# A change to a kernel

A Trainium2 kernel in raw Bass. Each change is traced through the code before it is run; then its result is given, and at the end why.

## The inputs

From the reference program:

~~~python
kernel_name = 'mk_lm_tower_d2_tok_ids256_r4_55a10f'
~~~

The reference program's inputs, by name, type and shape:

~~~text
x: int32 [8, 1024]
L0_tok_emb1: float32 [128, 64]
L0_tok_emb2: float32 [128, 64]
L0_tok_W: float32 [64, 128]
L0_tok_b: float32 [64]
L0_ffn_W1: float32 [64, 256]
L0_ffn_b1: float32 [256]
L0_ffn_Wg: float32 [256, 8]
L0_ffn_bg: float32 [8]
L0_ffn_Wd: float32 [8, 256, 64]
L0_ffn_bd: float32 [8, 64]
L1_attn_w1: float32 [128, 64]
L1_attn_b1: float32 [128]
L1_attn_wd: float32 [128, 1, 5]
L1_attn_bd: float32 [128]
L1_attn_gamma: float32 [128]
L1_attn_beta: float32 [128]
L1_attn_rmean: float32 [128]
L1_attn_rvar: float32 [128]
L1_attn_A: float32 [128]
L1_attn_Bm: float32 [128, 8]
L1_attn_Cm: float32 [128, 8]
L1_attn_Dv: float32 [128]
L1_attn_w2: float32 [64, 128]
L1_attn_b2: float32 [64]
L1_ffn_Wr: float32 [64, 64]
L1_ffn_br: float32 [64]
L1_ffn_W1: float32 [64, 64, 128]
L1_ffn_b1: float32 [64, 128]
L1_ffn_W2: float32 [64, 128, 64]
L1_ffn_b2: float32 [64, 64]
~~~

## The kernel

This version passes the check below. Parts that the changes do not touch are left out, as marked.

~~~python
from contextlib import ExitStack
import concourse.bass as bass
from concourse import mybir
ALU = mybir.AluOpType
ACT = mybir.ActivationFunctionType
AX = mybir.AxisListType.X
F32 = mybir.dt.float32
BF16 = mybir.dt.bfloat16
F16 = mybir.dt.float16
I32 = mybir.dt.int32
U32 = mybir.dt.uint32
P = 128
D = 64
SEQS, SEQ = 8, 1024
T = SEQ // P
HALVES = 2
TH = SEQS * T // HALVES
VOCAB = 128
HID = 256
CH = HID // P
E8 = 8
TAPS = 5
STATE = 8
EX = 64
HID2 = 128
TOP = 2
LN_EPS = 1e-5
BN_EPS = 1e-5
BLOCKS = TH * P * TOP // P + EX
GROUP = 4
GROUPS = BLOCKS // GROUP
IN_RANGE = "an expert is a count of 1 to 64 first blocks at or before a block, less one"
RING = 4
SLOTS = BLOCKS * P
W65 = D + 1
PARTS = 3
EX_BITS = 6
STAGE_E = 16
RSQRT_SEED = 0x5F3759DF
RSQRT_FIT = (1.87634855, -1.25160037, 0.37525265)
def lm_tower(nc, a, out):
    ctx = ExitStack()
    with ctx:
        def sb(name, shape, dt=F32):
            return ctx.enter_context(nc.sbuf_tensor(name, shape, dt))
        def sem(name):
            return ctx.enter_context(nc.semaphore(name))
        idx_dram = nc.dram_tensor("idx_dram", [2, SEQS * SEQ], BF16)
        xs_dram = [nc.dram_tensor(f"xs_dram{h}", [SLOTS, 2 * D], F16) for h in range(HALVES)]
        ys_dram = [nc.dram_tensor(f"ys_dram{h}", [SLOTS, D], F32) for h in range(HALVES)]
# ... lines 51 to 56 left out
        ffn_bd = sb("ffn_bd", [T * E8, T, D])
        ssm_w1t = sb("ssm_w1t", [P, PARTS, P], BF16)
        ssm_col = sb("ssm_col", [P, 8])
        ssm_taps = sb("ssm_taps", [P, TAPS])
        ssm_bc = sb("ssm_bc", [P, 2, STATE])
        ssm_bn = sb("ssm_bn", [P, 6])
        ssm_w2bc = sb("ssm_w2bc", [P, D])
        ssm_w2d = sb("ssm_w2d", [P, D])
        ssm_b2 = sb("ssm_b2", [P, D])
        moe_wr = sb("moe_wr", [P, PARTS, EX], BF16)
        moe_br = sb("moe_br", [P, EX])
        moe_w1 = sb("moe_w1", [P, PARTS, EX, HID2], BF16)
        moe_b1 = sb("moe_b1", [HID2, EX])
        moe_w2 = sb("moe_w2", [HID2, EX, D])
        ident = sb("ident", [P, P])
        ident16 = sb("ident16", [P, P], F16)
        before = sb("before", [P, P], BF16)
        ones = sb("ones", [P, P], BF16)
        iota_p = sb("iota_p", [P, 1])
        iota_e = sb("iota_e", [P, EX])
        rank_e8 = sb("rank_e8", [P, E8])
        idx_all = sb("idx_all", [P, 2, TH * P], BF16)
        idx_row = idx_all[:, :, 0:2 * SEQ]
        h_all = sb("h_all", [P, HALVES * TH, D])
        xn_all = sb("xn_all", [P, HALVES * TH, 2 * D], F16)
        top_val = sb("top_val", [P, HALVES * TH, TOP])
        top_idx = sb("top_idx", [P, HALVES * TH, TOP])
        hots = sb("hots", [P, 2, 2, SEQ], BF16)
        hot = [hots[:, s, :, :] for s in range(2)]
# ... lines 86 to 94 left out
        ering = sb("ering", [P, 4, 512])
# ... lines 96 to 110 left out
        def early(rows_, cols, dt=F32):
            v = gst[0:rows_, used[0] // (EX * (TH + 1) // 2), used[0] % (EX * (TH + 1) // 2):][:, 0:cols]
            used[0] += cols
            return v if dt == F32 else v.bitcast(dt)
# ... lines 115 to 117 left out
        table = early(VOCAB, 2 * D).rearrange("p (k d) -> p k d", k=2)
        ids = early(SEQS * T, P, I32)
        used[0] = EX * (TH + 1) // 2
        ids_i = early(SEQS * T, 2 * P, I32).rearrange("p (k n) -> p k n", k=2)
        ids_f = early(SEQS * T, 3 * P).rearrange("p (k n) -> p k n", k=3)
        ids_b = early(SEQS * T, P, BF16).rearrange("p (k n) -> p k n", k=2)
        ffn_w1f = ering[:, 0, 0:HID]
        moe_wrf = ering[:, 1, 0:EX]
        ssm_w1f = ering[:, 2, 0:P]
        moe_b1r = ering[0:EX, 3, 0:HID2]
        moe_w1f = h_all[:, TH:, :].rearrange("p t d -> p (t d)")[:, 0:STAGE_E * HID2]
        yconv = [ht[:, s, 0, :] for s in range(2)]
        ysilu = [ht[:, s, 1, :] for s in range(2)]
        pick = [ht[:, k, 0, :].bitcast(BF16).rearrange("p (t e) -> p t e", e=EX) for k in range(TOP)]
        cnt = up[:, :, :].rearrange("p a b -> p (a b)").rearrange("p (e t) -> p e t", e=EX)
        cum = gst[:, :, :].rearrange("p a b -> p (a b)").rearrange("p (e t) -> p e t", e=EX)
        place = up[:, :, :].rearrange("p a b -> p (a b)")[:, 0:TH * EX].rearrange("p (t e) -> p t e", e=EX)
        prod = gst[:, :, :].rearrange("p a b -> p (a b)")[:, 0:TH * EX].rearrange("p (t e) -> p t e", e=EX)
        nb = gate[:, 0:5, :, :].rearrange("p k t e -> p k (t e)")
        nb_i = gate[:, 6, :, :].rearrange("p t e -> p (t e)").bitcast(I32)
        eb = sb("eb", [P, 1])
        slot_f = gate[:, 5, :, :].rearrange("p t e -> p (t e)").rearrange("p (k t) -> p k t", t=TH)
        slot_i = gate[:, 0:3, :, :].rearrange("p a t e -> p a (t e)").bitcast(I32).rearrange("p a (k t) -> p a k t", t=TH)
        x_rows = [sb(f"x_rows{k}", [P, TOP, TH], I32) for k in range(HALVES)]
        y_rows = [sb(f"y_rows{k}", [P, TOP, TH], I32) for k in range(HALVES)]
        expert = [sb(f"expert{k}", [1, BLOCKS], I32) for k in range(HALVES)]
        gates = sb("gates", [P, HALVES * TH, 3])
        xbt = ering[:, 0:2, :].rearrange("p a n -> p (a n)").bitcast(F16).rearrange("p (u n) -> p u n", u=RING)
        hbt = [ht[:, u // 2, 1, u % 2 * GROUP * P:(u % 2 + 1) * GROUP * P] for u in range(RING)]
# ... lines 147 to 151 left out
        wide = [ctx.enter_context(nc.psum_tensor(f"wide{i}", [P, 512], F32)) for i in range(4)]
        trp = [ctx.enter_context(nc.psum_tensor(f"trp{i}", [P, 512], F32)) for i in range(2)]
        outp = [ctx.enter_context(nc.psum_tensor(f"outp{i}", [P, 512], F32)) for i in range(2)]
# ... lines 155 to 158 left out
        consts = sem("consts")
# ... lines 160 to 165 left out
        setup_t = sem("setup_t")
        setup_c = sem("setup_c")
# ... lines 168 to 173 left out
        LN = ("attention", "experts8", "ssm", "router")
# ... lines 175 to 189 left out
        picks_ready, place_mm, cnt_mm, cnt_ready = sem("picks_ready"), sem("place_mm"), sem("cnt_mm"), sem("cnt_ready")
        eb_ready, expert_mm, expert_ready, rows_ready = sem("eb_ready"), sem("expert_mm"), sem("expert_ready"), sem("rows_ready")
        gdiff_ready, gexp_done = sem("gdiff_ready"), sem("gexp_done")
        scattered = [sem(f"scattered{k}") for k in range(HALVES)]
        gathered = [sem(f"gathered{k}") for k in range(HALVES * TH // T)]
        xbt_loaded = [sem(f"xbt_loaded{u}") for u in range(RING)]
        yb_stored = [sem(f"yb_stored{u}") for u in range(RING)]
        hb_mm, hb_ready = sem("hb_mm"), sem("hb_ready")
        yb_mm, yb_ready = sem("yb_mm"), sem("yb_ready")
        w1_loaded, w1_split, b2_loaded, split_step = sem("w1_loaded"), sem("w1_split"), sem("b2_loaded"), sem("split_step")
        out_ready, out_stored = sem("out_ready"), sem("out_stored")
        N_SETUP_LOADS = 27
        TURNED = (3, 2, 2, 2)
        SJ = 2 * T
        LAST = SEQS - 1
        HALF = T // 2
        UNIT_LOOPS = SEQS // 2 - 1
        def row(v):
            return v.rearrange("(a n) -> a n", a=1)
        def bcast_rows(v, n):
            return row(v).to_broadcast([n, v.shape[0]])
        class Group:
            def __init__(self, i, n):
                self.i, self.n = i, n
            def __add__(self, k):
                return self.n + k if self.i is None else 2 * self.i + (self.n + k)
            def count(self, per, k):
                return self.n * per + k if self.i is None else self.i * (2 * per) + (self.n * per + k)
            def of_parity(self):
                return self.n // 2 + 1 if self.i is None else self.i + (self.n // 2 + 1)
            def tiles(self):
                return slice(self.n * T, (self.n + 1) * T) if self.i is None else bass.ds(self.i * (2 * T) + self.n * T, T)
            def before(self):
                return Group(self.i, self.n - 1)
            def after(self):
                return Group(self.i, self.n + 1)
        def parity(g):
            return g.n % 2
        def turn_bank(k):
            return k % 2
        SSM_AT = 7
        ZEROS = SLOTS * D // P // (TH * D)
        class Batch:
            def __init__(self, i, n):
                self.i, self.n = i, n
            def __add__(self, k):
                return self.n + k if self.i is None else RING * self.i + (self.n + k)
            def place(self):
                return self.n % RING
            def landed(self, half):
                turns = half * GROUPS // RING + self.n // RING + 1
                return 16 * turns if self.i is None else 16 * self.i + 16 * turns
            def at(self, per=1):
                return (slice(self.n * per, (self.n + 1) * per) if self.i is None else
                        bass.ds(self.i * (RING * per) + self.n * per, per))
        def experts(eng, half, g):
            return nc.values_load_multi_w_load_instructions(
                expert[half][0:1, g.at(GROUP)], engines=[eng.engine], min_val=0, max_val=EX - 1,
                skip_runtime_bounds_check_because=IN_RANGE)[1]
        def pipeline(eng, *steps):
            ahead = len(steps) - 1
            for n in range(-ahead, 0):
                for k, f in enumerate(steps):
                    if n + ahead - k >= 0:
                        f(Batch(None, n + ahead - k))
            rounds = (GROUPS - ahead) // RING
            with eng.Fori(0, rounds) as i:
                for n in range(RING):
                    for k, f in enumerate(steps):
                        f(Batch(i, n + ahead - k))
            for n in range(RING * rounds, GROUPS):
                for k, f in enumerate(steps):
                    if n + ahead - k < GROUPS:
                        f(Batch(None, n + ahead - k))
        def alone(eng):
            eng.sem_inc(waits_passed, 1)
        block = ctx.enter_context(nc.Block())
        @block.sync
        def _(sp):
            sp.dma_start(ids[:, :], a["x"].rearrange("b (t p) -> (b t) p", p=P)).then_inc(ids_loaded, 16)
            loads = [
                (emb[:, 0:D], a["L0_tok_emb1"]), (emb[:, D:2 * D], a["L0_tok_emb2"]),
                (tok_w[:, :], a["L0_tok_W"]), (tok_b[:, :], bcast_rows(a["L0_tok_b"], P)),
                (ffn_w1f[0:D, :], a["L0_ffn_W1"]), (ffn_w1f[D:P, :], a["L0_ffn_W1"]), (ffn_bg[:, :], bcast_rows(a["L0_ffn_bg"], P)),
                (ssm_w1[:, 0:D], a["L1_attn_w1"]), (ssm_w1[:, D:2 * D], a["L1_attn_w1"]), (ssm_w2[:, :], a["L1_attn_w2"]),
                (ssm_b2[:, :], bcast_rows(a["L1_attn_b2"], P)),
                (ssm_taps[:, :], a["L1_attn_wd"].rearrange("e a k -> e (a k)")),
                (ssm_bc[:, 0, :], a["L1_attn_Bm"]), (ssm_bc[:, 1, :], a["L1_attn_Cm"]),
                (moe_wrf[0:D, :], a["L1_ffn_Wr"]), (moe_wrf[D:P, :], a["L1_ffn_Wr"]), (moe_b1r, a["L1_ffn_b1"]), (moe_br[:, :], bcast_rows(a["L1_ffn_br"], P)),
                (ffn_wg[:, :, :], a["L0_ffn_Wg"].rearrange("(c p) e -> p c e", p=P)),
            ]
            for i, name in enumerate(("b1", "bd", "gamma", "beta", "rmean", "rvar", "A", "Dv")):
                loads.append((ssm_col[:, i:i + 1], a["L1_attn_" + name].rearrange("(p a) -> p a", a=1)))
            assert len(loads) == N_SETUP_LOADS
            for dst, src in loads:
                sp.dma_start(dst, src).then_inc(w_loaded, 16)
            for c in range(CH):
                sp.dma_start(ffn_b1[:, c:c + 1], a["L0_ffn_b1"].rearrange("(c p a) -> c p a", p=P, a=1)[c]).then_inc(bd_loaded, 16)
# ... lines 288 to 295 left out
            def load_idx(n):
                sp.dma_start(idx_row[:, :, n % 2 * SEQ:(n % 2 + 1) * SEQ],
                             idx_dram[:, n * SEQ:(n + 1) * SEQ].rearrange("(a k) n -> a k n", a=1).to_broadcast([P, 2, SEQ])
                             ).then_inc(idx_loaded[n % 2], 16)
            def next_idx(n):
                sp.wait_ge(hot_ready, n - 1)
                load_idx(n)
# ... lines 303 to 312 left out
            for c in range(EX // STAGE_E):
# ... lines 314 to 316 left out
                for k in range(2):
                    sp.dma_start(moe_w1f[k * D:(k + 1) * D, :].rearrange("p (e n) -> p e n", n=HID2), w).then_inc(w1_loaded, 16)
                if c < 2:
                    next_idx(c + 2)
# ... lines 321 to 323 left out
            sp.dma_start(moe_b2.rearrange("p e d -> p (e d)"),
                         bcast_rows(a["L1_ffn_b2"].rearrange("e d -> (e d)"), P)).then_inc(b2_loaded, 16)
            for half in range(HALVES):
                src = xs_dram[half][:, :].rearrange("(g r) d -> g r d", r=GROUP * P)
# ... lines 328 to 331 left out
                def load(g):
                    sp.dma_start(xbt[:, g.place(), :], src[g.at()].rearrange("a r d -> (a r) d"),
                                 transpose=True).then_inc(xbt_loaded[g.place()], 16)
                def refill(g):
                    sp.wait_ge(hb_mm, g + (half * GROUPS + 1 - RING))
                    load(g)
                def store(g):
                    sp.wait_ge(yb_ready, g + (half * GROUPS + 3))
                    sp.dma_start(dst[g.at()].rearrange("a p n -> p (a n)"),
                                 yb[:, g.place(), :, :].rearrange("p j d -> p (j d)")).then_inc(yb_stored[g.place()], 16)
# ... lines 342 to 354 left out
            for g in range(SEQS):
                sp.wait_ge(out_ready, g + 1)
                sp.dma_start(out_v[g], h_all[:, g * T:(g + 1) * T, :]).then_inc(out_stored, 16)
            sp.wait_ge(zero_stored, 16 * HALVES * per)
            sp.wait_ge(out_stored, 16 * SEQS)
        @block.gpsimd
        def _(pool):
            pool.memset(ident[:, :], 0.0).then_inc(consts, 1)
            pool.memset(before[:, :], 1.0).then_inc(consts, 1)
            pool.memset(ones[:, :], 1.0).then_inc(consts, 1)
            pool.wait_ge(consts, 3)
            pool.affine_select(out=ident[:, :], in_=ident[:, :], compare_op=ALU.not_equal, fill=1.0,
                               base=0, pattern=[[-1, P]], channel_multiplier=1).then_inc(consts, 1)
            pool.affine_select(out=before[:, :], in_=before[:, :], compare_op=ALU.is_gt, fill=0.0,
                               base=0, pattern=[[1, P]], channel_multiplier=-1).then_inc(consts, 1)
            pool.iota(iota_p[:, :], [[0, 1]], base=0, channel_multiplier=1,
                      allow_small_or_imprecise_dtypes=True).then_inc(consts, 1)
            pool.iota(iota_e[:, :], [[1, EX]], base=0, channel_multiplier=0,
                      allow_small_or_imprecise_dtypes=True).then_inc(consts, 1)
            pool.iota(rank_e8[:, :], [[-1, E8]], base=E8, channel_multiplier=0,
                      allow_small_or_imprecise_dtypes=True).then_inc(consts, 1)
            pool.wait_ge(consts, 8)
            pool.tensor_copy(ident16[:, :], ident[:, :]).then_inc(consts, 1)
            pool.wait_ge(bn_var, 2)
            pool.tensor_tensor(ssm_bn[:, 5:6], ssm_bn[:, 4:5], ssm_bn[:, 3:4], ALU.pow).then_inc(bn_rstd, 1)
            at = 0
            for c in range(EX // STAGE_E):
                pool.wait_ge(w1_loaded, 32 * (c + 1))
                for part in range(PARTS):
                    dst = moe_w1[:, part, c * STAGE_E:(c + 1) * STAGE_E, :].rearrange("p e n -> p (e n)")
                    pool.tensor_copy(dst, moe_w1f).then_inc(split_step, 1)
                    at += 1
                    pool.wait_ge(split_step, at)
                    if part < PARTS - 1:
                        pool.tensor_tensor(moe_w1f, moe_w1f, dst, ALU.subtract).then_inc(split_step, 1)
                        at += 1
                        pool.wait_ge(split_step, at)
                pool.sem_inc(w1_split, 1)
            for half in range(HALVES):
                pool.wait_ge(rows_ready, 2 * half + 1)
                pool.wait_ge(xn_saved, SEQS // HALVES * (half + 1))
                if half == 0:
                    pool.wait_ge(zero_stored, 16 * HALVES * (SLOTS * D // P // (TH * D)))
                for t in range(TH):
                    for k in range(TOP):
                        pool.indirect_dma_start(
                            out=xs_dram[half][:, :],
                            out_offset=bass.IndirectOffsetOnAxis(ap=x_rows[half][:, k, t:t + 1], axis=0),
                            in_=xn_all[:, half * TH + t, :], in_offset=None).then_inc(scattered[half], 16)
            for half in range(HALVES):
                if half == 0:
                    pool.wait_ge(scattered[1], 16 * TOP * TH)
                pool.wait_ge(rows_ready, 2 * half + 2)
                for u in range(RING):
                    pool.wait_ge(yb_stored[u], 16 * (half + 1) * GROUPS // RING + 16)
                for t in range(TH):
                    for k in range(TOP):
                        pool.indirect_dma_start(
                            out=yg[half][:, k, t, :], out_offset=None, in_=ys_dram[half][:, :],
                            in_offset=bass.IndirectOffsetOnAxis(ap=y_rows[half][:, k, t:t + 1], axis=0)
                        ).then_inc(gathered[(half * TH + t) // T], 16)
        @block.scalar
        def _(act):
            act.wait_ge(setup_t, 5)
            act.activation(emb_t[:, :], trp[0][:, 0:P], ACT.Copy).then_inc(setup_c, 1)
            act.activation(tok_wt[:, :], trp[0][:, P:P + D], ACT.Copy).then_inc(setup_c, 1)
            act.activation(ssm_w1f, trp[0][:, 2 * P:3 * P], ACT.Copy).then_inc(setup_c, 1)
            act.activation(moe_b1[:, :], trp[0][:, 3 * P:3 * P + EX], ACT.Copy).then_inc(setup_c, 1)
            act.wait_ge(w_loaded, 16 * N_SETUP_LOADS)
            act.activation(ssm_bn[:, 2:3], ssm_col[:, 6:7], ACT.Exp).then_inc(decay_ready, 1)
            def evacuate(q, stage):
                s = parity(q)
                for k in range(TURNED[stage]):
                    act.wait_ge(tr_ready[stage], q.count(TURNED[stage], k + 1))
                    if stage == 0:
                        dst, src = (xt, xt_high, xt_low)[k][s][:, :], trp[turn_bank(k)][:, :].bitcast(F16)
                    else:
                        dst, src = xt[s][:, k * 512:(k + 1) * 512], trp[turn_bank(k)][:, :].bitcast(F16)[:, 0:512]
                    act.activation(dst, src, ACT.Copy).then_inc(xt_ready[stage], 1)
            def tanh(q):
                s = parity(q)
                act.wait_ge(tok_mm, q + 1)
                act.activation(h[s][:, :, :].rearrange("p t d -> p (t d)"), outp[s][:, :], ACT.Tanh).then_inc(tanh_done, 1)
            def exponentials(q, first, last, earlier=True):
                for i in range(first, last):
                    act.wait_ge(s_ready, q.count(SJ, i + 1))
                    if i >= 4 or earlier:
                        act.wait_ge(pv_done, q.count(SJ, i - 3))
                    act.activation(ering[:, i % 4, :], wide[i % 4][:, :], ACT.Exp, scale=D ** -0.5).then_inc(exp_done, 1)
            def gelu(q):
                for g in range(2):
                    for c in range(CH):
                        b = g * 2 + c
                        act.wait_ge(h_ready, q.count(4, b + 1))
                        act.activation(ht[:, parity(q), c, g * 512:(g + 1) * 512], wide[b][:, :], ACT.Gelu,
                                       bias=ffn_b1[:, c:c + 1]).then_inc(gelu_done, 1)
            def gate_exp(q):
                s = parity(q)
                act.wait_ge(fd_ready, q + 1)
                act.activation(fe[s][:, :, :], fd[s][:, :, :], ACT.Exp).then_inc(fexp_done, 1)
            def selection(q):
                s = parity(q)
                act.wait_ge(selt_mm, q + 1)
                act.activation(selt[s][:, :], outp[s][0:T * E8, 64:64 + P], ACT.Copy).then_inc(selt_done, 1)
            def silu1(q):
                for g in range(2):
                    act.wait_ge(u_ready, q.count(2, g + 1))
                    act.activation(up[:, parity(q), pad + g * 512:pad + (g + 1) * 512], trp[g][:, :], ACT.Silu,
                                   bias=ssm_col[:, 0:1]).then_inc(silu1_done, 1)
            def silu2(q):
                s = parity(q)
                act.wait_ge(conv_done, q + 1)
                act.activation(ysilu[s], yconv[s], ACT.Silu, bias=ssm_bn[:, 1:2], scale=ssm_bn[:, 0:1]).then_inc(silu2_done, 1)
            def save_rows(q):
                act.activation(xn_all[:, q.tiles(), :], xs[parity(q)][:, :, 1:3, :].rearrange("p t k d -> p t (k d)"),
                               ACT.Copy).then_inc(xn_saved, 1)
            def unit(q, front=True, back=True, pre=True):
                prev = q.before()
                if front:
                    evacuate(q, 0)
                    exponentials(q, 0, SSM_AT + 3, earlier=back)
                if back:
                    evacuate(prev, 2)
                if front:
                    exponentials(q, SSM_AT + 3, SSM_AT + 4, earlier=back)
                if back:
                    silu1(prev)
                if front:
                    exponentials(q, SSM_AT + 4, 2 * T, earlier=back)
                if back:
                    silu2(prev)
                if front:
                    evacuate(q, 1)
                    gelu(q)
                if back:
                    evacuate(prev, 3)
                    save_rows(prev)
                if front:
                    gate_exp(q)
                if pre:
                    tanh(q.after())
                if front:
                    selection(q)
            def route(half):
                for k in range(4):
                    act.wait_ge(cnt_mm, 4 * half + k + 1)
                    bank = (trp + outp)[k]
                    act.activation(cnt[:, 16 * k:16 * (k + 1), 1:TH + 1],
                                   bank[:, :].rearrange("p (e t) -> p e t", t=TH), ACT.Copy).then_inc(cnt_ready, 1)
                act.wait_ge(gdiff_ready, half + 1)
                act.activation(gates[:, half * TH:(half + 1) * TH, 2], gates[:, half * TH:(half + 1) * TH, 2],
# ... lines 506 to 508 left out
            tanh(Group(None, 0))
            unit(Group(None, 0), back=False)
            act.wait_ge(zero_stored, 16 * HALVES * ZEROS)
            with act.Fori(0, UNIT_LOOPS) as i:
                unit(Group(i, 1))
                unit(Group(i, 2))
            route(0)
            unit(Group(None, LAST), pre=False)
            unit(Group(None, SEQS), front=False, pre=False)
            route(1)
            for half in range(HALVES):
                def hidden(g):
                    u = g.place()
                    es = experts(act, half, g)
                    act.wait_ge(hb_mm, g + (half * GROUPS + 1))
                    for j, e in enumerate(es):
                        last = act.activation(hbt[u][:, j * P:(j + 1) * P], wide[u][:, j * P:(j + 1) * P], ACT.Relu,
                                              bias=moe_b1[:, bass.ds(e, 1)])
                    last.then_inc(hb_ready, 1)
                pipeline(act, hidden)
        @block.tensor
        def _(pe):
            pe.wait_ge(consts, 9)
            pe.wait_ge(w_loaded, 16 * N_SETUP_LOADS)
            pe.transpose(trp[0][:, 0:P], emb[:, :], ident[:, :]).then_inc(setup_t, 1)
            pe.transpose(trp[0][:, P:P + D], tok_w[:, :], ident[0:D, 0:D]).then_inc(setup_t, 1)
            pe.transpose(trp[0][:, 2 * P:3 * P], ssm_w1[:, :], ident[:, :]).then_inc(setup_t, 1)
            pe.transpose(trp[1][:, 0:D], ssm_w2[:, :], ident[0:D, 0:D]).then_inc(setup_t, 1)
            pe.transpose(trp[0][:, 3 * P:3 * P + EX], moe_b1r, ident[0:EX, 0:EX]).then_inc(setup_t, 1)
            pe.wait_ge(setup_c, 2)
            for k in range(2):
                pe.matmul(outp[k][:, 0:D], emb_t[k * D:(k + 1) * D, :], tok_wt[k * D:(k + 1) * D, :],
                          start=True, stop=True).then_inc(table_mm, 1)
            pe.wait_ge(table_ready, 1)
            pe.wait_ge(setup_c, 4)
            pe.wait_ge(setup_done, 1)
            pe.wait_ge(bd_loaded, 16 * (2 * CH + T))
            def transposes(q, stage, after_ssm=True):
                if stage == 1 and after_ssm:
                    pe.wait_ge(silu1_done, q.count(2, 0))
                for k in range(TURNED[stage]):
                    pe.wait_ge(xn_ready[stage], q.count(TURNED[stage], k + 1))
                    if k == 2:
                        pe.wait_ge(xt_ready[stage], q.count(TURNED[stage], 1))
                    alone(pe)
                    first = (1, 0, 2)[k] if stage == 0 else 1
                    for j in range(T if stage == 0 else HALF):
                        t = j if stage == 0 else k * HALF + j
                        rows_ = xs[parity(q)][:, t, first:first + 2, :].rearrange("p k d -> p (k d)")
                        last = pe.transpose(trp[turn_bank(k)][:, :].bitcast(F16)[:, j * P:(j + 1) * P], rows_, ident16[:, :])
                    last.then_inc(tr_ready[stage], 1)
            def xt_there(q, stage, k=None):
                pe.wait_ge(xt_ready[stage], q.count(TURNED[stage], TURNED[stage] if k is None else k + 1))
            def by_parts(out_, weights, moving, weights_move=False):
                for part in range(PARTS):
                    w = weights(part)
                    last = pe.matmul(out_, moving if weights_move else w, w if weights_move else moving,
                                     start=(part == 0), stop=(part == PARTS - 1))
                return last
            def embedding(q):
                s = parity(q)
                pe.wait_ge(hot_ready, q + 1)
                for t in range(T):
                    for k in range(2):
                        for part in range(3):
                            last = pe.matmul(outp[s][:, t * D:(t + 1) * D], hot[s][:, k, t * P:(t + 1) * P],
                                             table_parts[:, part, k, :], start=(k + part == 0), stop=(k + part == 3))
                last.then_inc(tok_mm, 1)
            def scores(q, i, earlier):
# ... lines 578 to 585 left out
                pe.matmul(wide[i % 4][:, :], xt[s][:, m * P:(m + 1) * P], xt_low[s][:, g * 512:(g + 1) * 512],
                          start=False, stop=True).then_inc(s_ready, 1)
            def weighted(q, i):
                s = parity(q)
# ... lines 590 to 634 left out
            def selection_turned(q):
                s = parity(q)
                pe.wait_ge(selp_ready, q + 1)
                alone(pe)
                pe.transpose(outp[s][0:T * E8, 64:64 + P], selp[s][:, :, :].rearrange("p t e -> p (t e)"), ident[:, :]).then_inc(selt_mm, 1)
            def expert_biases(q):
                s = parity(q)
                pe.wait_ge(selt_done, q + 1)
                pe.matmul(outp[s][:, :], selt[s][:, :], ffn_bd[:, :, :].rearrange("p t d -> p (t d)"),
                          start=True, stop=True).then_inc(bd_ready, 1)
            def ssm_in(q):
                xt_there(q, 2)
                for g in range(2):
                    by_parts(trp[g][:, :], lambda part: ssm_w1t[:, part, :],
                             xt[parity(q)][:, g * 512:(g + 1) * 512]).then_inc(u_ready, 1)
# ... lines 650 to 658 left out
            def router(q):
# ... lines 660 to 666 left out
                last.then_inc(rlog_ready, 1)
            def unit(q, front=True, back=True, pre=True):
                prev = q.before()
                if front:
                    transposes(q, 0)
                    xt_there(q, 0)
                    def beside(i):
                        if back and i == SSM_AT:
                            transposes(prev, 2)
                        if back and i == SSM_AT + 1:
                            ssm_in(prev)
                    attention(q, back, beside)
                elif back:
                    transposes(prev, 2)
                    ssm_in(prev)
                if back:
                    ssm_out(prev)
                if front:
                    hidden_layer(q, back)
                elif back:
                    router(prev)
                if pre:
                    if back:
                        pe.wait_ge(logits_read, prev + 1)
                    embedding(q.after())
                if front:
                    expert_layer(q, range(4, T))
                    selection_turned(q)
                    expert_biases(q)
            def route(half):
                pe.wait_ge(picks_ready, half + 1)
                for k in range(4):
                    for first in range(TOP):
                        last = pe.matmul((trp + outp)[k][:, :], ones[:, :],
                                         pick[first][:, :, 16 * k:16 * (k + 1)].rearrange("p t e -> p e t"),
                                         start=(first == 0), stop=(first == TOP - 1))
                    last.then_inc(cnt_mm, 1)
                for k in range(4):
                    for first in range(TOP):
                        last = pe.matmul(wide[k][:, :], before[:, :],
                                         pick[first][:, 8 * k:8 * (k + 1), :].rearrange("p t e -> p (t e)"),
                                         start=(first == 0), stop=(first == TOP - 1))
                    last.then_inc(place_mm, 1)
                pe.wait_ge(eb_ready, half + 1)
                pe.matmul(outp[0][0:1, 0:BLOCKS], eb[:, :], ident[:, 0:BLOCKS], start=True, stop=True).then_inc(expert_mm, 1)
            embedding(Group(None, 0))
            unit(Group(None, 0), back=False)
            with pe.Fori(0, UNIT_LOOPS) as i:
                unit(Group(i, 1))
                unit(Group(i, 2))
            route(0)
            pe.wait_ge(expert_ready, 1)
            unit(Group(None, LAST), pre=False)
            unit(Group(None, SEQS), front=False, pre=False)
            route(1)
            pe.wait_ge(expert_ready, HALVES)
            pe.wait_ge(moe_loaded, 16)
            pe.wait_ge(w1_split, EX // STAGE_E)
            held = {}
            for half in range(HALVES):
                before_ = half * GROUPS
                def up_projection(g):
                    u = g.place()
                    es = held[u] = experts(pe, half, g)
                    pe.wait_ge(xbt_loaded[u], g.landed(half))
                    for j, e in enumerate(es):
                        last = by_parts(wide[u][:, j * P:(j + 1) * P],
                                        lambda part: moe_w1[:, part, bass.ds(e, 1), :].rearrange("p a n -> p (a n)"),
                                        xbt[:, u, j * P:(j + 1) * P])
                    last.then_inc(hb_mm, 1)
                def between(g):
                    pass
                def down_projection(g):
                    u, o = g.place(), g.n % 2
                    es = experts(pe, half, g) if u < 2 else held[u]
                    pe.wait_ge(hb_ready, g + (before_ + 1))
                    pe.wait_ge(yb_ready, g + (before_ + 1))
                    for j, e in enumerate(es):
                        last = pe.matmul(outp[o][:, j * D:(j + 1) * D], hbt[u][:, j * P:(j + 1) * P],
                                         moe_w2[:, bass.ds(e, 1), :].rearrange("p a n -> p (a n)"), start=True, stop=True)
                    last.then_inc(yb_mm, 1)
                pipeline(pe, up_projection, between, down_projection)
        @block.vector
        def _(dve):
            at = [0]
            base = [None]
            def step(ins):
                at[0] += 1
                ins.then_inc(dve_step, 1)
                dve.wait_ge(dve_step, at[0] if base[0] is None else base[0] + at[0])
            def all_done():
                dve.wait_ge(dve_step, at[0] if base[0] is None else base[0] + at[0])
            def lagging(ins):
                at[0] += 1
                ins.then_inc(dve_step, 1)
                dve.wait_ge(dve_step, at[0] - 1 if base[0] is None else base[0] + (at[0] - 1))
            def halves(op):
                for k in range(2):
                    lagging(op(slice(k * HALF, (k + 1) * HALF)))
# ... lines 766 to 782 left out
            step(dve.tensor_copy(ids_f[:, 0, :], ids_i[:, 0, :]))
            step(dve.tensor_scalar(ids_f[:, 1, :], ids_f[:, 0, :], 0.0, float(VOCAB), ALU.is_lt, ALU.mult))
            step(dve.tensor_tensor(ids_f[:, 2, :], ids_f[:, 0, :], ids_f[:, 1, :], ALU.add))
            step(dve.tensor_scalar(ids_b[:, 0, :], ids_f[:, 2, :], 0.0, float(VOCAB - 1), ALU.max, ALU.min))
            dve.tensor_copy(ids_b[:, 1, :], ids_i[:, 1, :]).then_inc(ids_ready, 1)
            dve.wait_ge(w_loaded, 16 * N_SETUP_LOADS)
            dve.memset(ssm_bn[:, 3:4], -0.5).then_inc(bn_var, 1)
            dve.tensor_scalar(ssm_bn[:, 4:5], ssm_col[:, 5:6], BN_EPS, None, ALU.add).then_inc(bn_var, 1)
            dve.wait_ge(bn_rstd, 1)
            step(dve.tensor_tensor(ssm_bn[:, 0:1], ssm_bn[:, 5:6], ssm_col[:, 2:3], ALU.mult))
            step(dve.tensor_tensor(ssm_bn[:, 4:5], ssm_col[:, 1:2], ssm_col[:, 4:5], ALU.subtract))
            step(dve.tensor_tensor(ssm_bn[:, 4:5], ssm_bn[:, 4:5], ssm_bn[:, 0:1], ALU.mult))
            step(dve.tensor_tensor(ssm_bn[:, 1:2], ssm_bn[:, 4:5], ssm_col[:, 3:4], ALU.add))
            step(dve.tensor_tensor(ssm_bc[:, 0, :], ssm_bc[:, 0, :], ssm_bc[:, 1, :], ALU.mult))
            step(dve.tensor_reduce(ssm_bn[:, 3:4], ssm_bc[:, 0, :], AX, ALU.add))
            dve.wait_ge(setup_t, 5)
            step(dve.tensor_scalar(ssm_w2bc[:, :], trp[1][:, 0:D], ssm_bn[:, 3:4], None, ALU.mult))
            step(dve.tensor_scalar(ssm_w2d[:, :], trp[1][:, 0:D], ssm_col[:, 7:8], None, ALU.mult))
            dve.wait_ge(table_mm, 2)
            step(dve.tensor_copy(table[:, 0, :], outp[0][:, 0:D]))
            step(dve.tensor_tensor(table[:, 1, :], outp[1][:, 0:D], tok_b[:, :], ALU.add))
            for part in range(3):
                step(dve.tensor_copy(table_parts[:, part, :, :], table[:, :, :]))
                if part < 2:
                    step(dve.tensor_tensor(table[:, :, :], table[:, :, :], table_parts[:, part, :, :], ALU.subtract))
            dve.sem_inc(table_ready, 1)
            dve.wait_ge(setup_c, 4)
            for src, parts in ((ffn_w1f, ffn_w1), (ssm_w1f, ssm_w1t), (moe_wrf, moe_wr)):
                for part in range(PARTS):
                    step(dve.tensor_copy(parts[:, part, :], src))
                    if part < PARTS - 1:
                        step(dve.tensor_tensor(src, src, parts[:, part, :], ALU.subtract))
            dve.wait_ge(decay_ready, 1)
            dve.wait_ge(consts, 9)
            dve.sem_inc(setup_done, 2)
            def bc(ap, shape):
                return ap.to_broadcast(shape)
            SH = [P, T, D]
            def layernorm(src, s):
                alone(dve)
                step(dve.tensor_reduce(stat[:, 0, :], src, AX, ALU.add))
                halves(lambda t: dve.scalar_tensor_tensor(xc[:, t, :], bc(stat[:, 0, t].unsqueeze(2), [P, HALF, D]), -1.0 / D,
                                                          src[:, t, :], ALU.mult, ALU.add))
                halves(lambda t: dve.tensor_tensor(xn[s][:, t, 0:D], xc[:, t, :], xc[:, t, :], ALU.mult))
                halves(lambda t: dve.tensor_reduce(stat[:, 1, t], xn[s][:, t, 0:D], AX, ALU.add))
                all_done()
                step(dve.tensor_scalar(stat[:, 1, :], stat[:, 1, :], 1.0 / D, LN_EPS, ALU.mult, ALU.add))
                x, y, t_, v = (stat[:, k, :] for k in (1, 2, 3, 5))
                step(dve.tensor_scalar(y.bitcast(I32), x.bitcast(I32), -0.5, float(RSQRT_SEED), ALU.mult, ALU.add))
                step(dve.tensor_tensor(t_, y, y, ALU.mult))
                step(dve.tensor_tensor(t_, t_, x, ALU.mult))
# ... lines 834 to 861 left out
            G = [P, T, E8]
# ... lines 863 to 881 left out
                def product(t):
                    dve.wait_ge(d_ready, q.count(T, t + 1))
                    return dve.tensor_tensor(dtmp[s][:, t % 2, :, :], wide[t % 4][:, :].rearrange("p (e d) -> p e d", d=D),
                                             bc(selp[s][:, t, :].unsqueeze(2), [P, E8, D]), ALU.mult)
                def total(t):
                    return dve.tensor_reduce(acc[:, t, :], dtmp[s][:, t % 2, :, :].rearrange("p e d -> p d e"), AX, ALU.add)
# ... lines 888 to 895 left out
            def add_experts(q):
                s = parity(q)
                step(dve.tensor_tensor(h[s][:, :, :], h[s][:, :, :], acc[:, :, :], ALU.add))
                dve.wait_ge(bd_ready, q + 1)
                step(dve.tensor_tensor(h[s][:, :, :], outp[s][:, :].rearrange("p (t d) -> p t d", d=D), h[s][:, :, :], ALU.add))
# ... lines 901 to 910 left out
            def scan(q):
                s = parity(q)
                dve.wait_ge(silu2_done, q + 1)
                step(dve.tensor_tensor_scan(gst[:, s, 0:SEQ], bc(ssm_bn[:, 2:3], [P, SEQ]), ysilu[s], 0.0, ALU.mult, ALU.add))
                dve.sem_inc(scan_done, 1)
# ... lines 916 to 925 left out
            def logits(q):
                s = parity(q)
                dve.wait_ge(rlog_ready, q + 1)
                step(dve.tensor_tensor(lg[s][:, :, :], outp[s][:, :].rearrange("p (t e) -> p t e", e=EX),
                                       bc(moe_br[:, :].unsqueeze(1), [P, T, EX]), ALU.add))
                dve.sem_inc(logits_read, 1)
# ... lines 932 to 943 left out
            def one_hot(q):
                s = parity(q)
                dve.wait_ge(idx_loaded[s], q.of_parity() * 16)
                step(dve.tensor_scalar(hot[s][:, :, :], idx_row[:, :, s * SEQ:(s + 1) * SEQ], iota_p[:, 0:1], None, ALU.is_equal))
                dve.sem_inc(hot_ready, 1)
            def first_rows(q):
                s = parity(q)
                dve.wait_ge(tanh_done, q + 1)
                layernorm(h[s][:, :, :], s)
                split(0, s)
            def unit(q, front=True, back=True, pre=True):
                prev, s = q.before(), parity(q)
                if back:
                    layernorm(h[1 - s][:, :, :], 1 - s)
                    split(2, 1 - s)
                if front:
                    context(q, 0)
                if back and s == 0:
                    top_two(prev.before())
                if back:
                    convolution(prev)
                if front:
                    context(q, 1)
                if back:
                    scan(prev)
                if front:
                    layernorm(h[s][:, :, :], s)
                    split(1, s)
                if back:
                    add_ssm(prev)
                if pre:
                    one_hot(q.after())
                if back:
                    logits(prev)
                if front:
                    expert_gate(q)
                    select(q, range(4))
                if pre:
                    first_rows(q.after())
                if front:
                    select(q, range(4, T))
                    add_experts(q)
                if back and s == 0:
                    top_two(prev)
            def route(half):
                tiles = slice(half * TH, (half + 1) * TH)
                OH = [P, TH, EX]
# ... lines 991 to 1005 left out
                step(dve.tensor_tensor_scan(nb[:, 1, :], bc(seg_keep[:, 0, 1:2], [P, EX]), nb[:, 0, :], 0.0, ALU.mult, ALU.add))
                step(dve.tensor_tensor(nb[:, 2, :], nb[:, 1, :], nb[:, 0, :], ALU.subtract))
                step(dve.tensor_scalar(nb[:, 4, :], nb[:, 2, :], iota_p[:, 0:1], None, ALU.is_le))
                step(dve.tensor_reduce(eb[:, :], nb[:, 4, :], AX, ALU.add))
                dve.sem_inc(eb_ready, 1)
                step(dve.tensor_scalar(nb[:, 3, :], nb[:, 2, :], float(P), None, ALU.mult))
                for k in range(4):
                    dve.wait_ge(place_mm, 4 * half + k + 1)
                    step(dve.tensor_tensor(place[:, 8 * k:8 * (k + 1), :], wide[k][:, :].rearrange("p (t e) -> p t e", e=EX),
                                           cum[:, :, 8 * k:8 * (k + 1)].rearrange("p e t -> p t e"), ALU.add))
                dve.wait_ge(expert_mm, half + 1)
                step(dve.tensor_scalar(expert[half][:, :], outp[0][0:1, 0:BLOCKS], -1.0, None, ALU.add))
                dve.sem_inc(expert_ready, 1)
                step(dve.tensor_tensor(place, place, bc(nb[:, 3, :].unsqueeze(1), OH), ALU.add))
                for k in range(TOP):
                    step(dve.tensor_tensor(prod, place, pick[k], ALU.mult))
                    step(dve.tensor_reduce(slot_f[:, k, :], prod, AX, ALU.add))
                step(dve.tensor_copy(x_rows[half][:, :, :], slot_f[:, :, :]))
                dve.sem_inc(rows_ready, 1)
                step(dve.tensor_scalar(slot_i[:, 0, :, :], x_rows[half][:, :, :], ~(GROUP * P - 1), None, ALU.bitwise_and))
                step(dve.tensor_scalar(slot_i[:, 1, :, :], x_rows[half][:, :, :], P - 1, 2, ALU.bitwise_and, ALU.logical_shift_left))
                step(dve.tensor_scalar(slot_i[:, 2, :, :], x_rows[half][:, :, :], 7, GROUP - 1, ALU.logical_shift_right, ALU.bitwise_and))
                step(dve.tensor_tensor(slot_i[:, 0, :, :], slot_i[:, 0, :, :], slot_i[:, 1, :, :], ALU.bitwise_or))
                step(dve.tensor_tensor(y_rows[half][:, :, :], slot_i[:, 0, :, :], slot_i[:, 2, :, :], ALU.bitwise_or))
# ... lines 1030 to 1041 left out
            def two_units(i):
                unit(Group(i, 1))
                unit(Group(i, 2))
# ... lines 1045 to 1076 left out
DVE_MAIN = 294
def kernel(**inputs):
# ... lines 1079 to 1084 left out
    for name, v in inputs.items():
        v = _np.ascontiguousarray(v)
        arrays[f"in_{name}"] = v
        handles[name] = nc.dram_tensor(f"in_{name}", v.shape, _mybir.dt.from_np(v.dtype), kind="ExternalInput").ap()
    result = nc.dram_tensor("out_0", (SEQS, SEQ, D), F32, kind="ExternalOutput").ap()
# ... lines 1090 to 1093 left out
~~~

## The check

Each version is built for the chip and then run in the instruction-level simulator with its race detector on. The run must end, and the outputs must be finite and agree with the reference within bounds. A version can fail by a data race, a semaphore race, a deadlock, NaN or inf, wrong values, a read of memory that it has not written, or a refusal by the build. The simulator fills memory that was never written with NaN and refuses most reads of bytes that still belong to an earlier tile.

## Change 1, to the kernel above

~~~diff
--- before.py
+++ after.py
@@ -66,7 +66,10 @@
         moe_wr = sb("moe_wr", [P, PARTS, EX], BF16)
         moe_br = sb("moe_br", [P, EX])
         moe_w1 = sb("moe_w1", [P, PARTS, EX, HID2], BF16)
-        moe_b1 = sb("moe_b1", [HID2, EX])
+        moe_b1s = sb("moe_b1s", [P, HID2], BF16)
+        moe_b1l = sb("moe_b1l", [P, HID2], BF16)
+        block_of = [sb(f"block_of{k}", [P, BLOCKS], BF16) for k in range(HALVES)]
+        expert_p = sb("expert_p", [P, 1])
         moe_w2 = sb("moe_w2", [HID2, EX, D])
         ident = sb("ident", [P, P])
         ident16 = sb("ident16", [P, P], F16)
@@ -124,7 +127,7 @@
         ffn_w1f = ering[:, 0, 0:HID]
         moe_wrf = ering[:, 1, 0:EX]
         ssm_w1f = ering[:, 2, 0:P]
-        moe_b1r = ering[0:EX, 3, 0:HID2]
+        moe_b1f = ering[:, 3, 0:HID2]
         moe_w1f = h_all[:, TH:, :].rearrange("p t d -> p (t d)")[:, 0:STAGE_E * HID2]
         yconv = [ht[:, s, 0, :] for s in range(2)]
         ysilu = [ht[:, s, 1, :] for s in range(2)]
@@ -198,7 +201,7 @@
         yb_mm, yb_ready = sem("yb_mm"), sem("yb_ready")
         w1_loaded, w1_split, b2_loaded, split_step = sem("w1_loaded"), sem("w1_split"), sem("b2_loaded"), sem("split_step")
         out_ready, out_stored = sem("out_ready"), sem("out_stored")
-        N_SETUP_LOADS = 27
+        N_SETUP_LOADS = 28
         TURNED = (3, 2, 2, 2)
         SJ = 2 * T
         LAST = SEQS - 1
@@ -275,7 +278,7 @@
                 (ssm_b2[:, :], bcast_rows(a["L1_attn_b2"], P)),
                 (ssm_taps[:, :], a["L1_attn_wd"].rearrange("e a k -> e (a k)")),
                 (ssm_bc[:, 0, :], a["L1_attn_Bm"]), (ssm_bc[:, 1, :], a["L1_attn_Cm"]),
-                (moe_wrf[0:D, :], a["L1_ffn_Wr"]), (moe_wrf[D:P, :], a["L1_ffn_Wr"]), (moe_b1r, a["L1_ffn_b1"]), (moe_br[:, :], bcast_rows(a["L1_ffn_br"], P)),
+                (moe_wrf[0:D, :], a["L1_ffn_Wr"]), (moe_wrf[D:P, :], a["L1_ffn_Wr"]), (moe_b1f[0:EX, :], a["L1_ffn_b1"]), (moe_b1f[EX:P, :], a["L1_ffn_b1"]), (moe_br[:, :], bcast_rows(a["L1_ffn_br"], P)),
                 (ffn_wg[:, :, :], a["L0_ffn_Wg"].rearrange("(c p) e -> p c e", p=P)),
             ]
             for i, name in enumerate(("b1", "bd", "gamma", "beta", "rmean", "rvar", "A", "Dv")):
@@ -415,11 +418,10 @@
                         ).then_inc(gathered[(half * TH + t) // T], 16)
         @block.scalar
         def _(act):
-            act.wait_ge(setup_t, 5)
+            act.wait_ge(setup_t, 4)
             act.activation(emb_t[:, :], trp[0][:, 0:P], ACT.Copy).then_inc(setup_c, 1)
             act.activation(tok_wt[:, :], trp[0][:, P:P + D], ACT.Copy).then_inc(setup_c, 1)
             act.activation(ssm_w1f, trp[0][:, 2 * P:3 * P], ACT.Copy).then_inc(setup_c, 1)
-            act.activation(moe_b1[:, :], trp[0][:, 3 * P:3 * P + EX], ACT.Copy).then_inc(setup_c, 1)
             act.wait_ge(w_loaded, 16 * N_SETUP_LOADS)
             act.activation(ssm_bn[:, 2:3], ssm_col[:, 6:7], ACT.Exp).then_inc(decay_ready, 1)
             def evacuate(q, stage):
@@ -519,12 +521,8 @@
             for half in range(HALVES):
                 def hidden(g):
                     u = g.place()
-                    es = experts(act, half, g)
                     act.wait_ge(hb_mm, g + (half * GROUPS + 1))
-                    for j, e in enumerate(es):
-                        last = act.activation(hbt[u][:, j * P:(j + 1) * P], wide[u][:, j * P:(j + 1) * P], ACT.Relu,
-                                              bias=moe_b1[:, bass.ds(e, 1)])
-                    last.then_inc(hb_ready, 1)
+                    act.activation(hbt[u], wide[u][:, :], ACT.Relu).then_inc(hb_ready, 1)
                 pipeline(act, hidden)
         @block.tensor
         def _(pe):
@@ -534,13 +532,12 @@
             pe.transpose(trp[0][:, P:P + D], tok_w[:, :], ident[0:D, 0:D]).then_inc(setup_t, 1)
             pe.transpose(trp[0][:, 2 * P:3 * P], ssm_w1[:, :], ident[:, :]).then_inc(setup_t, 1)
             pe.transpose(trp[1][:, 0:D], ssm_w2[:, :], ident[0:D, 0:D]).then_inc(setup_t, 1)
-            pe.transpose(trp[0][:, 3 * P:3 * P + EX], moe_b1r, ident[0:EX, 0:EX]).then_inc(setup_t, 1)
             pe.wait_ge(setup_c, 2)
             for k in range(2):
                 pe.matmul(outp[k][:, 0:D], emb_t[k * D:(k + 1) * D, :], tok_wt[k * D:(k + 1) * D, :],
                           start=True, stop=True).then_inc(table_mm, 1)
             pe.wait_ge(table_ready, 1)
-            pe.wait_ge(setup_c, 4)
+            pe.wait_ge(setup_c, 3)
             pe.wait_ge(setup_done, 1)
             pe.wait_ge(bd_loaded, 16 * (2 * CH + T))
             def transposes(q, stage, after_ssm=True):
@@ -708,7 +705,7 @@
                                          start=(first == 0), stop=(first == TOP - 1))
                     last.then_inc(place_mm, 1)
                 pe.wait_ge(eb_ready, half + 1)
-                pe.matmul(outp[0][0:1, 0:BLOCKS], eb[:, :], ident[:, 0:BLOCKS], start=True, stop=True).then_inc(expert_mm, 1)
+                pe.matmul(outp[0][:, 0:BLOCKS], eb[:, :].to_broadcast([P, P]), ident[:, 0:BLOCKS], start=True, stop=True).then_inc(expert_mm, 1)
             embedding(Group(None, 0))
             unit(Group(None, 0), back=False)
             with pe.Fori(0, UNIT_LOOPS) as i:
@@ -728,11 +725,18 @@
                 def up_projection(g):
                     u = g.place()
                     es = held[u] = experts(pe, half, g)
+                    mine = block_of[half][:, g.at(GROUP)]
+                    pe.matmul(wide[u][:, :], moe_b1s[:, :], mine.unsqueeze(2).to_broadcast([P, GROUP, P]),
+                              start=True, stop=False)
+                    pe.matmul(wide[u][:, :], moe_b1l[0:EX, :], mine[0:EX, :].unsqueeze(2).to_broadcast([EX, GROUP, P]),
+                              start=False, stop=True)
                     pe.wait_ge(xbt_loaded[u], g.landed(half))
                     for j, e in enumerate(es):
-                        last = by_parts(wide[u][:, j * P:(j + 1) * P],
-                                        lambda part: moe_w1[:, part, bass.ds(e, 1), :].rearrange("p a n -> p (a n)"),
-                                        xbt[:, u, j * P:(j + 1) * P])
+                        for part in range(PARTS):
+                            last = pe.matmul(wide[u][:, j * P:(j + 1) * P],
+                                             moe_w1[:, part, bass.ds(e, 1), :].rearrange("p a n -> p (a n)"),
+                                             xbt[:, u, j * P:(j + 1) * P], start=False, stop=(part == PARTS - 1),
+                                             skip_group_check=True)
                     last.then_inc(hb_mm, 1)
                 def between(g):
                     pass
@@ -795,7 +799,7 @@
             step(dve.tensor_tensor(ssm_bn[:, 1:2], ssm_bn[:, 4:5], ssm_col[:, 3:4], ALU.add))
             step(dve.tensor_tensor(ssm_bc[:, 0, :], ssm_bc[:, 0, :], ssm_bc[:, 1, :], ALU.mult))
             step(dve.tensor_reduce(ssm_bn[:, 3:4], ssm_bc[:, 0, :], AX, ALU.add))
-            dve.wait_ge(setup_t, 5)
+            dve.wait_ge(setup_t, 4)
             step(dve.tensor_scalar(ssm_w2bc[:, :], trp[1][:, 0:D], ssm_bn[:, 3:4], None, ALU.mult))
             step(dve.tensor_scalar(ssm_w2d[:, :], trp[1][:, 0:D], ssm_col[:, 7:8], None, ALU.mult))
             dve.wait_ge(table_mm, 2)
@@ -806,14 +810,22 @@
                 if part < 2:
                     step(dve.tensor_tensor(table[:, :, :], table[:, :, :], table_parts[:, part, :, :], ALU.subtract))
             dve.sem_inc(table_ready, 1)
-            dve.wait_ge(setup_c, 4)
+            dve.wait_ge(setup_c, 3)
             for src, parts in ((ffn_w1f, ffn_w1), (ssm_w1f, ssm_w1t), (moe_wrf, moe_wr)):
                 for part in range(PARTS):
                     step(dve.tensor_copy(parts[:, part, :], src))
                     if part < PARTS - 1:
                         step(dve.tensor_tensor(src, src, parts[:, part, :], ALU.subtract))
+            step(dve.tensor_copy(moe_b1s[:, :], moe_b1f))
+            step(dve.tensor_tensor(moe_b1f, moe_b1f, moe_b1s[:, :], ALU.subtract))
+            step(dve.tensor_copy(moe_b1s[EX:P, :], moe_b1f[EX:P, :]))
+            step(dve.tensor_copy(moe_b1l[:, :], moe_b1f))
+            step(dve.tensor_tensor(moe_b1f, moe_b1f, moe_b1l[:, :], ALU.subtract))
+            step(dve.tensor_copy(moe_b1l[:, :], moe_b1f))
             dve.wait_ge(decay_ready, 1)
             dve.wait_ge(consts, 9)
+            step(dve.tensor_scalar(expert_p[:, :], iota_p[:, :], float(EX), -float(EX), ALU.is_ge, ALU.mult))
+            step(dve.scalar_tensor_tensor(expert_p[:, :], expert_p[:, :], 1.0, iota_p[:, :], ALU.add, ALU.add))
             dve.sem_inc(setup_done, 2)
             def bc(ap, shape):
                 return ap.to_broadcast(shape)
@@ -1015,6 +1027,7 @@
                                            cum[:, :, 8 * k:8 * (k + 1)].rearrange("p e t -> p t e"), ALU.add))
                 dve.wait_ge(expert_mm, half + 1)
                 step(dve.tensor_scalar(expert[half][:, :], outp[0][0:1, 0:BLOCKS], -1.0, None, ALU.add))
+                step(dve.tensor_scalar(block_of[half][:, :], outp[0][:, 0:BLOCKS], expert_p[:, 0:1], None, ALU.is_equal))
                 dve.sem_inc(expert_ready, 1)
                 step(dve.tensor_tensor(place, place, bc(nb[:, 3, :].unsqueeze(1), OH), ALU.add))
                 for k in range(TOP):
~~~

### Trace

1. The hunks, in order.
 - Buffers: `moe_b1` goes. New are `moe_b1s` and `moe_b1l` [128,128] BF16, two `block_of` [128,128] BF16 and `expert_p` [128,1].
 - `moe_b1r` becomes `moe_b1f = ering[:, 3, 0:HID2]`, all partitions.
 - `N_SETUP_LOADS` goes from 27 to 28, and `L1_ffn_b1` is loaded into both halves.
 - ACT: `setup_t` wait 5→4, the fourth setup copy goes, and `hidden` becomes one Relu over `wide[u]` without bias.
 - PE: the fifth transpose goes, `setup_c` wait 4→3, and the expert matmul now fills 128 rows of `outp[0]`. `up_projection` puts two bias matmuls first, and all weight matmuls have `start=False`.
 - DVE: `setup_t` 4, `setup_c` 3, six split steps, two `expert_p` steps, one `block_of` step per half.

2. Load count. The printed list has 7 entries on its first two lines besides others, so a difference is easier: the old list passed its assert at 27, and one entry became two. That gives 28, and `assert len(loads) == N_SETUP_LOADS` holds. Every printed wait uses the name, so it becomes 448.

3. Setup semaphores. PE now increments `setup_t` for embedding, `tok_w`, `ssm_w1` and `ssm_w2`: 4. ACT and DVE wait for 4. ACT increments `setup_c` for `emb_t`, `tok_wt` and `ssm_w1f`: 3. PE waits 2 and then 3, and DVE waits 3 before splitting `ssm_w1f`. Nothing printed still asks for 5 or 4. ACT reads `trp[0]` while DVE reads `trp[1]`, which are different banks. PE's next use of `trp` follows its `setup_c` 3 and `setup_done` waits.

4. Who writes `moe_b1f`, and does anything overwrite it early? DMA fills rows 0..63 and 64..127; DVE passed `w_loaded` 448 before the split. The next printed writer of `ering[:, 3, :]` is ACT's exponential i=3, behind `s_ready`. PE can give that only after `setup_done`, and `dve.sem_inc(setup_done, 2)` comes after all six steps. The order is closed.

5. Split arithmetic. `moe_b1s` = bf16(b) on all rows; `moe_b1f` becomes r1. `moe_b1s[64:128]` = bf16(r1). `moe_b1l` = bf16(r1), `moe_b1f` becomes r2, and `moe_b1l` = bf16(r2). Does the early value of `moe_b1l` leak? It is overwritten by the last copy. Rows 0..63 of `s`, rows 64..127 of `s` and rows 0..63 of `l` sum to three bf16 parts. Each instruction is in `step`, which waits for completion, so the same-engine read-after-write warning in the Trainium skill's VectorE page is met.

6. `expert_p`. For p=0: 0+1+0=1. For p=63: 64. For p=64: -64+1+64=1. For p=127: -64+1+127=64. `iota_p` is behind `consts` 9. `eb[n]` is one more than the expert, as `-1.0` for `expert` shows, so rows p and p+64 both match expert p. No offset error remains.

7. Expert matmul. BLOCKS = 32·128·2/128 + 64 = 128. The stationary operand is `eb` repeated over 128 columns, the moving one `ident[:, 0:128]`; out[m,n] = eb[n] on every row, at most 64 and exact in fp32. It writes 512 of the bank's 2048 bytes. `expert` still reads row 0. DVE reads all rows for `block_of` as [128,128] with a [P,1] fp32 scalar, a single PSUM input and an SBUF bf16 output, which is legal. Step 0 in the one free dimension of `eb`, which is only read here, is an ordinary element step.

8. Can PE reuse `outp[0]` before DVE's new read? `block_of` is written before `dve.sem_inc(expert_ready, 1)`. PE waits for 1 after `route(0)` and for `HALVES` after `route(1)`. Both new reads and both `block_of` buffers are covered before any bias matmul.

9. Bias matmuls moved ahead of `xbt_loaded`. They write `wide[u]` earlier: is ACT still reading it for group g-4? PE's order is up(g), then down(g-2). Before up(g) stands down(g-3), whose `pe.wait_ge(hb_ready, g + (before_ + 1))`, with its own group, is g-2. Trips:
 - g=0..2, half 0: the banks were last read by DVE in `place`, before `expert_ready` 2.
 - g=3: down(0) precedes, but its bank too was last read by DVE in `place`, before `expert_ready` 2.
 - g=4 (u=0): down(1) waited for `hb_ready` 2, so hidden(0) is done.
 - g=17: down(14) waited for 15, so hidden(13) is done.
 - g=31: down(28) waited for 29, so hidden(27) is done.
 - half 1, g=0: down(31) waited for 32, so all half-0 reads are done.
 The `xbt` wait never guarded the bank; the down wait does. There is no collision.

10. Accumulation bits. The first bias matmul has `start=True` over 128 partitions × 512 columns: it clears the bank's bits, overwrites and sets them. The second, with K=64, adds. Then for j=0..3 three parts add to columns 128j..128j+127. Does a later `start=True` erase a neighbouring j, as a bank-wide clear would? None is left in the group; the next one in that bank is for g+4. The PSUM page of the Trainium skill states that a matmul without `first_mm` adds where the bit is set, and every column has it. The group was closed by `stop=True`, and `skip_group_check=True` covers the reopened slices.

11. Row extents: K=128, K=64 at row 0, then K=128 in one bank. Is it the row-tile hazard? That concerns tiles in different rows running at once; here rows 0..63 are contained in the full array's rows, and the Trainium skill has matmuls start and complete in program order. It closes on overlapping rows.

12. Operand shapes. `mine` is [128,4]; unsqueezed and broadcast to [128,4,128] it is 512 columns, matching `wide[u]`, in one bank. Both operands are bf16. In the loop `g.at(4)` is `bass.ds(16*i + 4*n, 4)`; the largest trip is i=6, n=3+2, start 116, end 120. The epilogue reaches 124..128, inside 128. A register-held moving offset is also used by `moe_w2`. PE gains some address registers; the pressure cannot be totalled from the printed lines.

13. `hidden`. `hbt[u]` is [P,512], matching the bank. One increment per group leaves `hb_ready` at 32 per half. Its write waits for `hb_mm` g+1, and up(g) follows down(g-3) on PE, so down(g-4)'s read of `hbt[u]` is complete. `pick` occupies `ht[:, k, 0]` and `hbt` occupies `ht[:, k, 1]`, so DVE's later `prod` reads are disjoint. Removing ACT's expert loads removes only reads.

14. DVE counters. `step` increments `at[0]` itself, so eight new setup steps shift the later waits. `DVE_MAIN = 294` is used in omitted lines. The changed steps lie in setup and `route`, outside the `two_units` body, and the constant's size suits a two-unit body. The uses in `looped` and neighbouring lines cannot be checked.

15. Space. The change adds 256+256+512+4 bytes and removes 256: 772 bytes per partition, small. The total cannot be formed.

16. Weighing. No fault was found. The riskiest new access is the bias matmul writing `wide[u]` before `xbt_loaded`; down(g-3)'s `hb_ready` wait closes it, with `expert_ready` for the first trips. What remains is unseen use of `DVE_MAIN`, space and registers. The forecast is a pass.

Verdict before the run: it passes the check (chance of passing: 86 in 100).

### Result

The version passed the check. It also gave the right result on a Trainium2 chip.

## Why change 1 passed

A near version failed with a data race:

~~~text
RaceCondition: Serialization hazard (Pool instruction with Q7 core 4 writing SBUF partitions 64-79 then Pool instruction with Q7 core 0 writing SBUF partitions 64-79): the earlier instruction is Pool instruction #13 and engine Pool is only synchronized with Pool instructions through #7 when the current instruction issues; two Q7 cores both reading, or both writing, the same 16 SBUF partitions at the same time can corrupt data and hang the Pool engine (seen on trn2 hardware). Make the Pool engine wait for the earlier instruction's completion before it issues the current one.
Earlier instruction:
[cut]
~~~

From that version to this one:

~~~diff
--- before.py
+++ after.py
@@ -377,9 +377,5 @@
             pool.iota(rank_e8[:, :], [[-1, E8]], base=E8, channel_multiplier=0,
                       allow_small_or_imprecise_dtypes=True).then_inc(consts, 1)
-            pool.iota(expert_p[0:EX, :], [[0, 1]], base=1, channel_multiplier=1,
-                      allow_small_or_imprecise_dtypes=True).then_inc(consts, 1)
-            pool.iota(expert_p[EX:P, :], [[0, 1]], base=1, channel_multiplier=1,
-                      allow_small_or_imprecise_dtypes=True).then_inc(consts, 1)
-            pool.wait_ge(consts, 10)
+            pool.wait_ge(consts, 8)
             pool.tensor_copy(ident16[:, :], ident[:, :]).then_inc(consts, 1)
             pool.wait_ge(bn_var, 2)
@@ -531,5 +527,5 @@
         @block.tensor
         def _(pe):
-            pe.wait_ge(consts, 11)
+            pe.wait_ge(consts, 9)
             pe.wait_ge(w_loaded, 16 * N_SETUP_LOADS)
             pe.transpose(trp[0][:, 0:P], emb[:, :], ident[:, :]).then_inc(setup_t, 1)
@@ -734,5 +730,5 @@
                               start=True, stop=False)
                     pe.matmul(wide[u][:, :], moe_b1l[0:EX, :], mine[0:EX, :].unsqueeze(2).to_broadcast([EX, GROUP, P]),
-                              start=False, stop=False)
+                              start=False, stop=True)
                     pe.wait_ge(xbt_loaded[u], g.landed(half))
                     for j, e in enumerate(es):
@@ -828,5 +824,7 @@
             step(dve.tensor_copy(moe_b1l[:, :], moe_b1f))
             dve.wait_ge(decay_ready, 1)
-            dve.wait_ge(consts, 11)
+            dve.wait_ge(consts, 9)
+            step(dve.tensor_scalar(expert_p[:, :], iota_p[:, :], float(EX), -float(EX), ALU.is_ge, ALU.mult))
+            step(dve.scalar_tensor_tensor(expert_p[:, :], expert_p[:, :], 1.0, iota_p[:, :], ALU.add, ALU.add))
             dve.sem_inc(setup_done, 2)
             def bc(ap, shape):
~~~

The easiest place to break was the building of `expert_p`, whose two partition halves each count from 1 to 64. The near version did it with two Pool `iota` instructions, one of them starting at partition EX = 64. The Q7 cores are counted from the operand's start partition, so Q7 core 0 of that instruction writes partitions 64-79. In an instruction that starts at 0, core 4 writes them.

The message names that overlap, and says that Pool was synchronized only through #7 while the earlier instruction was #13. The pair is not named. The later one is likely `pool.iota(expert_p[EX:P, :], ...)`. The earlier is likely a full-height `iota` such as `rank_e8`, since `expert_p[0:EX, :]` needs cores 0 to 3 only. No printed Pool wait stood between them. The rule comes from the message: Pool must wait for the earlier completion.

Here DVE forms the column from `iota_p` after `dve.wait_ge(consts, 9)`, with `float(EX), -float(EX), ALU.is_ge, ALU.mult` and then an add of 1 and `iota_p`. Rows 0, 63, 64 and 127 give 1, 64, 1 and 64. Both instructions are in `step`, before `setup_done`.

The early bias write to `wide[u]` also holds: before up(g), down(g-3) has waited for `hb_ready` g-2 in half 0, so ACT has read group g-4.

The trace in hindsight. The forecast was right. Step 9 closed the bank reuse, and step 6 the values of `expert_p` and their wait on `consts` 9. Step 2 is false in "7 entries on its first two lines": those lines hold 4. The old list has 19 entries plus 8 columns, 27, so its total of 28 stands.

Step 14 rested on left-out uses of `DVE_MAIN`, and step 10 partly on what `skip_group_check=True` permits. Steps 12 and 15 left registers and total space open. The pass settles these doubts for this version. The trace never took up which Q7 cores write which partitions; the near version's Pool overlap is absent here. The near version on a chip: not run.

To carry over. When a per-partition constant is built in pieces on Pool, map each piece's Q7 cores from its own start partition and check for a completion wait or an explicit drain after any earlier Pool instruction whose different core reads the same 16 partitions that the piece reads, or writes the same 16 that it writes.
